# A change to a kernel

A Trainium2 kernel in Tile for eight cores. Each change is traced through the code before it is run; then its result is given, and at the end why.

## The inputs

From the reference program:

~~~python
kernel_name = 'mk_cond_seq_d1_seqx_r4_8a4a62'
~~~

The reference program's inputs, by name, type and shape, before any split over the cores:

~~~text
x: bfloat16 [16, 256, 256]
cond_1024: bfloat16 [16, 256]
L0_cond_adaln_mamba_w: bfloat16 [256, 768]
L0_cond_adaln_mamba_b: bfloat16 [768]
L0_cond_adaln_mlp_w: bfloat16 [256, 768]
L0_cond_adaln_mlp_b: bfloat16 [768]
L0_cond_mlp_w1: bfloat16 [256, 512]
L0_cond_mlp_w2: bfloat16 [256, 512]
L0_cond_mlp_w3: bfloat16 [512, 256]
L0_cond_fwd_in_w: bfloat16 [256, 1024]
L0_cond_fwd_xproj_w: bfloat16 [512, 640]
L0_cond_fwd_dt_bias: bfloat16 [512]
L0_cond_fwd_A_log: bfloat16 [512, 64]
L0_cond_fwd_D: bfloat16 [512]
L0_cond_fwd_out_w: bfloat16 [512, 256]
L0_cond_bwd_in_w: bfloat16 [256, 1024]
L0_cond_bwd_xproj_w: bfloat16 [512, 640]
L0_cond_bwd_dt_bias: bfloat16 [512]
L0_cond_bwd_A_log: bfloat16 [512, 64]
L0_cond_bwd_D: bfloat16 [512]
L0_cond_bwd_out_w: bfloat16 [512, 256]
~~~

## The kernel

This version passes the check below. Lines that stand in the diff are not repeated here, as marked.

~~~python
# ... lines 1 to 4 stand in the diff
ACTF = mybir.ActivationFunctionType
ENG = mybir.EngineType
EPS = 1e-5
PRE = "L0_cond_"
DIRS = ("fwd", "bwd")
# ... lines 10 to 16 stand in the diff
def kernel(tc, ins, outs):
# ... lines 18 to 27 stand in the diff
        ones = cp.tile([1, 128], BF, name="ones")
        nc.gpsimd.memset(IJ[:], 0.0)
        def diag(ap, n, base, step):
            nc.gpsimd.affine_select(out=ap, in_=ap, pattern=[[step, n]], compare_op=ALU.not_equal, fill=1.0, base=base, channel_multiplier=1)
        diag(IJ[:, 0, :], 128, 0, -1)
        diag(IJ[:, 1, 0:64], 64, -63, 1)
        diag(IJ[:, 1, 64:128], 64, -127, 1)
        diag(IJ[:, 2, 64:128], 64, 0, -1)
        diag(IJ[:, 2, 0:64], 64, -64, -1)
        nc.gpsimd.memset(M32[:], 0.0)
        for l in range(4):
            diag(M32[:], 32, -32 * l, -1)
        nc.gpsimd.memset(M64[:], 0.0)
# ... lines 41 to 51 stand in the diff
            dtX[d] = cp.tile([128, 8, L], BF, name=f"dtX_{d}")
            Ut[d] = cp.tile([128, 4, 512], BF, name=f"Ut_{d}")
# ... lines 54 to 65 stand in the diff
            rs = pool.tile([128, 4], F32, name=f"rs_{name}")
            xn = pool.tile([128, 4, 256], BF, name=f"xn_{name}")
            for k in range(4):
# ... lines 69 to 322 stand in the diff
        ):
            def tmisc():
                return ps2.tile([128, 512], F32, name="tmisc")
            w1 = tp.tile([128, 2, 512], BF, name="w1")
            w2 = tp.tile([128, 2, 512], BF, name="w2")
            w3 = tp.tile([128, 4, 256], BF, name="w3")
            nc.sync.dma_start(out=w1[:], in_=W["mlp_w1"].rearrange("(k p) n -> p k n", p=128))
            nc.sync.dma_start(out=w2[:], in_=W["mlp_w2"].rearrange("(k p) n -> p k n", p=128))
            nc.sync.dma_start(out=w3[:], in_=W["mlp_w3"].rearrange("(k p) n -> p k n", p=128))
            for f, d in enumerate(DIRS):
                yg[d] = tp.tile([128, 4, T], BF, name=f"yg_{d}")
                for tb in range(4):
                    ps = tmisc()
                    for dg in range(4):
                        o = ps[:, dg * 128:(dg + 1) * 128]
                        nc.tensor.matmul(o, lhsT=ysb[d][:, tb, dg * 128:(dg + 1) * 128], rhs=IJ[:, (2, 0)[f], :], start=True, stop=False)
                        nc.tensor.matmul(o, lhsT=dD[d][:, dg, :], rhs=xs[d][:, dg, tb * 128:(tb + 1) * 128], start=False, stop=True)
                    s = slice(tb * 128, (tb + 1) * 128)
                    nc.vector.tensor_tensor(out=yg[d][:, :, s], in0=ps[:].rearrange("p (g t) -> p g t", g=4), in1=sz[d][:, :, s], op=ALU.mult)
            ob = tp.tile([128, 4, 256], BF, name="ob")
            for k in range(4):
                ps = tmisc()
                for dg in range(4):
                    nc.tensor.matmul(ps[:, :256], lhsT=yg["bwd"][:, dg, k * 128:(k + 1) * 128], rhs=ow["bwd"][:, dg, :], start=(dg == 0), stop=(dg == 3))
                nc.vector.tensor_copy(out=ob[:, k, :], in_=ps[:, :256])
            x1 = tp.tile([128, 4, 256], F32, name="x1")
            for k in range(4):
                ps = tmisc()
                nc.tensor.matmul(ps[:, :256], lhsT=IJ[:, 1, :], rhs=ob[:, 3 - k, :], start=True, stop=False)
                for dg in range(4):
                    nc.tensor.matmul(ps[:, :256], lhsT=yg["fwd"][:, dg, k * 128:(k + 1) * 128], rhs=ow["fwd"][:, dg, :], start=False, stop=(dg == 3))
                nc.vector.tensor_tensor(out=x1[:, k, :], in0=ps[:, :256], in1=g1[:], op=ALU.mult)
                nc.vector.tensor_tensor(out=x1[:, k, :], in0=x1[:, k, :], in1=xt[:, k, :], op=ALU.add)
            xn2 = layernorm(tp, x1, "ln2")
            h2T = tp.tile([128, 2, 4, 128], BF, name="h2T")
            for dm in range(2):
                ps = tmisc()
                for tb in range(4):
                    nc.tensor.matmul(ps[:, tb * 128:(tb + 1) * 128], lhsT=xn2[:, tb, dm * 128:(dm + 1) * 128], rhs=IJ[:, 0, :], start=True, stop=True)
                for bp in range(2):
                    s = slice(bp * 64, bp * 64 + 64)
                    nc.vector.tensor_scalar(out=h2T[:, dm, :, s], in0=ps[:].rearrange("p (k t) -> p k t", k=4)[:, :, s], scalar1=m2[:, 2 + dm, bp:bp + 1], scalar2=m2[:, dm, bp:bp + 1], op0=ALU.mult, op1=ALU.add)
            gT = tp.tile([128, 4, T], BF, name="gT")
            for m in range(4):
                p1 = tmisc()
                for k in range(2):
                    nc.tensor.matmul(p1[:], lhsT=w1[:, k, m * 128:(m + 1) * 128], rhs=h2T[:, k].rearrange("p a b -> p (a b)"), start=(k == 0), stop=(k == 1))
                sg1 = tp.tile([128, T], BF, name="sg1", bufs=2)
                nc.scalar.activation(out=sg1[:], in_=p1[:], func=ACTF.Silu)
                p2 = tmisc()
                for k in range(2):
                    nc.tensor.matmul(p2[:], lhsT=w2[:, k, m * 128:(m + 1) * 128], rhs=h2T[:, k].rearrange("p a b -> p (a b)"), start=(k == 0), stop=(k == 1))
                nc.vector.tensor_tensor(out=gT[:, m, :], in0=p2[:], in1=sg1[:], op=ALU.mult)
            fin = tp.tile([128, 4, 256], BF, name="fin")
            for k in range(4):
                ps = tmisc()
                for m in range(4):
                    nc.tensor.matmul(ps[:, :256], lhsT=gT[:, m, k * 128:(k + 1) * 128], rhs=w3[:, m, :], start=(m == 0), stop=(m == 3))
                ft = tp.tile([128, 256], F32, name="ft", bufs=2)
                nc.vector.tensor_tensor(out=ft[:], in0=ps[:, :256], in1=g2[:], op=ALU.mult)
                nc.vector.tensor_tensor(out=fin[:, k, :], in0=ft[:], in1=x1[:, k, :], op=ALU.add)
            every = tp.tile([128, 8, 1024], BF, name="every")
            with tc.collective(replica_groups=[list(range(8))], shared_outs=[every[:]], sems=1) as cc:
                (recv,) = cc.sems
                cc.remote_dma_broadcast_einops(every[:], fin[:].rearrange("p k d -> p (k d)"), remote_sem=recv, repeat="R p f -> S p R f")
                cc.wait_inc(recv, 16, acquire=[every[:]])
            for r in range(8):
                for bp in range(2):
                    eng = (nc.sync, nc.scalar)[(r + bp) % 2]
                    eng.dma_start(out=out[2 * r + 1 - bp].rearrange("(k p) d -> p k d", p=64), in_=every[bp * 64:bp * 64 + 64, r, :].rearrange("p (k d) -> p k d", k=4))
~~~

## The check

Each version is built for the chip and then run in the instruction-level simulator with its race detector on. The run must end, and the outputs must be finite and agree with the reference within bounds. A version can fail by a data race, a semaphore race, a deadlock, NaN or inf, wrong values, a read of memory that it has not written, or a refusal by the build. The simulator fills memory that was never written with NaN and refuses most reads of bytes that still belong to an earlier tile. Tile gives a tile its slot at its first write; tiles of one tag take their slots in the order in which the code first writes them, while other ready work may be reordered; a deadlock over slots is found when the kernel is built. The race detector takes semaphore waits and drains, with what follows from them, as order. Queue order serves between TensorE's matmuls and transposes, except in the row-tile case below; on another engine it does not order a compute instruction's write after an earlier compute instruction's read, whatever the distance. It also counts as data races, when nothing orders them, two engines on one PSUM bank and 32-partition quadrant, reads included; two matmuls from different row tiles of one tiling mode into one bank and quadrant; and two Pool instructions in which different Q7 cores both read or both write the same 16 partitions, the cores being counted from each operand's start partition. A wait on an engine's compute instruction covers its earlier compute instructions. Most reads of SBUF or PSUM bytes last written under another tensor's name are refused, padding included.

## Change 1, to the kernel above

~~~diff
--- before.py
+++ after.py
@@ -1,4 +1,4 @@
-from concourse import bass, mybir
+from concourse import mybir
 BF = mybir.dt.bfloat16
 F32 = mybir.dt.float32
 ALU = mybir.AluOpType
@@ -10,7 +10,6 @@
 T = 512
 L = 256
 TC = 8
-NCH = L // TC
 def input_shard_spec():
     ax = ("core_a", "core_b", "hbm")
     return {"x": (ax, None, None), "cond_1024": (ax, None)}
@@ -18,10 +17,7 @@
     nc = tc.nc
     W = {k[len(PRE):]: v[:] for k, v in ins.items() if k.startswith(PRE)}
     x, cond, out = ins["x"][:], ins["cond_1024"][:], outs[0][:]
-    with (
-        tc.sbuf_pool(name="const", bufs=1) as cp,
-        tc.tile_pool(name="dram", bufs=1, space=bass.MemoryType.DRAM) as dp,
-    ):
+    with tc.sbuf_pool(name="const", bufs=1) as cp:
         IJ = cp.tile([128, 3, 128], BF, name="IJ")
         M32 = cp.tile([128, 32], BF, name="M32")
         M64 = cp.tile([128, 64], BF, name="M64")
@@ -41,11 +37,11 @@
         for l in range(2):
             diag(M64[:], 64, -64 * l, -1)
         nc.gpsimd.memset(ones[:], 1.0)
+        mhalf = cp.tile([128, 4], F32, name="mhalf")
+        nc.gpsimd.memset(mhalf[:], -0.5)
         xt = cp.tile([128, 4, 256], BF, name="xt")
-        for bp in range(2):
-            nc.sync.dma_start(out=xt[bp * 64:bp * 64 + 64], in_=x[1 - bp].rearrange("(k p) d -> p k d", p=64))
         ow, dD = {}, {}
-        xs, sz, dtX, Ut, Ax, dcb, yg, ysb, CT = {}, {}, {}, {}, {}, {}, {}, {}, {}
+        xs, sz, dtX, Ut, Ax, dcb, yg, ysb, CT, bc = {}, {}, {}, {}, {}, {}, {}, {}, {}, {}
         for d in DIRS:
             xs[d] = cp.tile([128, 4, T], BF, name=f"xs_{d}")
             sz[d] = cp.tile([128, 4, T], BF, name=f"sz_{d}")
@@ -54,12 +50,13 @@
             Ax[d] = cp.tile([128, 2, 8, 64], BF, name=f"Ax_{d}")
             dcb[d] = cp.tile([128, 4, 64], BF, name=f"dcb_{d}")
             CT[d] = cp.tile([128, L], BF, name=f"CT_{d}")
+            bc[d] = cp.tile([128, 4, 128], BF, name=f"bc_{d}")
             ysb[d] = cp.tile([128, 4, 512], BF, name=f"ysb_{d}")
-            nc.gpsimd.memset(Ax[d][:], 0.0)
+            dD[d] = cp.tile([128, 4, 128], BF, name=f"dD_{d}")
+            ow[d] = cp.tile([128, 4, 256], BF, name=f"ow_{d}")
         g1 = cp.tile([128, 256], F32, name="g1")
         g2 = cp.tile([128, 256], F32, name="g2")
         m2 = cp.tile([128, 4, 2], F32, name="m2")
-        bxd = dp.tile([2, 4, 2, 128, 32 * 64], BF, name="bxd")
         def layernorm(pool, src, name):
             st = pool.tile([128, 4, 6], F32, name=f"st_{name}")
             mv = pool.tile([128, 4, 2], F32, name=f"mv_{name}")
@@ -69,254 +66,346 @@
                 nc.vector.bn_stats(out=st[:, k, :], in_=src[:, k, :])
                 nc.vector.bn_aggr(out=mv[:, k, :], in_=st[:, k, :])
             nc.vector.tensor_scalar(out=rs[:], in0=mv[:, :, 1], scalar1=EPS, scalar2=None, op0=ALU.add)
-            nc.scalar.activation(out=rs[:], in_=rs[:], func=ACTF.Ln)
-            nc.scalar.activation(out=rs[:], in_=rs[:], func=ACTF.Exp, scale=-0.5)
+            nc.gpsimd.tensor_tensor(out=rs[:], in0=rs[:], in1=mhalf[:], op=ALU.pow)
             for k in range(4):
                 nc.vector.tensor_scalar(out=xn[:, k, :], in0=src[:, k, :], scalar1=mv[:, k, 0:1], scalar2=rs[:, k:k + 1], op0=ALU.subtract, op1=ALU.mult)
             return xn
+        CH = [2, 2, 4] + [TC] * (L // TC - 1)
+        CT0 = [sum(CH[:c]) for c in range(len(CH))]
+        CHUNK = [c for c, n in enumerate(CH) for _ in range(n)]
+        ORDER = [(c, f, g0, r) for c, n in enumerate(CH) for f in range(2) for g0 in range(0, 8, 16 // n) for r in range(2)]
+        Bx, E, A, Y, H, TMP, Cx = {}, {}, {}, {}, {}, {}, {}
         with (
-            tc.sbuf_pool(name="pre", bufs=1) as pp,
-            tc.psum_pool(name="psP", bufs=6) as ps0,
+            tc.sbuf_pool(name="early", bufs=1) as ep,
+            tc.psum_pool(name="psA", bufs=2) as psA,
+            tc.manual_schedule(engines={ENG.PE, ENG.DVE, ENG.Activation, ENG.Pool}),
         ):
-            def misc():
-                return ps0.tile([128, 512], F32, name="misc")
-            zero = pp.tile([128, 2048], BF, name="zero")
-            nc.vector.memset(zero[:], 0.0)
-            for di in range(2):
-                nc.gpsimd.dma_start(out=bxd[di].rearrange("a h p f -> p (a h) f"), in_=zero[:].unsqueeze(1).to_broadcast([128, 8, 2048]))
-            cT = pp.tile([128, 2, 2], BF, name="cT")
-            for k in range(2):
-                for bp in range(2):
-                    nc.scalar.dma_start(out=cT[:, k, bp:bp + 1], in_=cond[1 - bp, k * 128:(k + 1) * 128].unsqueeze(1))
-            adw, adb, inw, xpw, alog, dtb, Dk = {}, {}, {}, {}, {}, {}, {}
-            for s in ("mamba", "mlp"):
-                adw[s] = pp.tile([128, 2, 768], BF, name=f"adw_{s}")
-                nc.scalar.dma_start(out=adw[s][:], in_=W[f"adaln_{s}_w"].rearrange("(k p) n -> p k n", p=128))
-                adb[s] = pp.tile([1, 768], BF, name=f"adb_{s}")
-                nc.scalar.dma_start(out=adb[s][:], in_=W[f"adaln_{s}_b"].unsqueeze(0))
-            for d in DIRS:
-                inw[d] = pp.tile([128, 2, 1024], BF, name=f"inw_{d}")
-                nc.sync.dma_start(out=inw[d][:], in_=W[f"{d}_in_w"].rearrange("(k p) n -> p k n", p=128))
-                xpw[d] = pp.tile([128, 4, 640], BF, name=f"xpw_{d}")
-                nc.sync.dma_start(out=xpw[d][:], in_=W[f"{d}_xproj_w"].rearrange("(k p) n -> p k n", p=128))
-                alog[d] = pp.tile([128, 8, 64], BF, name=f"alog_{d}")
-                for r in range(2):
+            emitted = 0
+            def make_B(d, tb, h, lo, hi, eng):
+                if lo == 0:
+                    Bx[d, tb, h] = ep.tile([128, 32, 64], BF, name=f"Bx_{d}", bufs=2)
+                n = hi - lo
+                eng.tensor_tensor(out=Bx[d, tb, h][:, lo:hi], in0=bc[d][:, tb, 0:64].unsqueeze(1).to_broadcast([128, n, 64]), in1=M64[:, 32 * h + lo:32 * h + hi].unsqueeze(2).to_broadcast([128, n, 64]), op=ALU.mult)
+            def put_C(d, tb, h):
+                view = Cx[d, h][:].rearrange("p (t s) -> p t s", s=65)[:, :, 32 * h]
+                t0 = tb * 64 + h * 32
+                nc.gpsimd.tensor_copy(out=view, in_=CT[d][:, t0:t0 + 32])
+            def make_E(d, c, eng):
+                e = E[d, c] = ep.tile([128, 8, TC, 32], BF, name=f"E_{d}", bufs=2)
+                n, t0 = CH[c], CT0[c]
+                eng.tensor_tensor(out=e[:, :, 0:n], in0=dtX[d][:, :, t0:t0 + n].unsqueeze(3).to_broadcast([128, 8, n, 32]), in1=M32[:].unsqueeze(1).unsqueeze(1).to_broadcast([128, 8, n, 32]), op=ALU.mult)
+            def bank():
+                nonlocal emitted
+                if emitted >= len(ORDER):
+                    return
+                c, f, g0, r = ORDER[emitted]
+                emitted += 1
+                d, n = DIRS[f], CH[c]
+                G = 16 // n
+                if g0 == 0 and r == 0:
+                    A[d, c] = ep.tile([128, TC, 512], BF, name=f"A_{d}", bufs=3)
+                ag = psA.tile([128, 512], F32, name="arg")
+                R = slice(r * 64, r * 64 + 64)
+                for g in range(G):
                     for b in range(2):
-                        nc.scalar.dma_start(out=alog[d][(2 * r + b) * 32:(2 * r + b + 1) * 32], in_=W[f"{d}_A_log"].rearrange("(g r p) s -> r p g s", r=2, p=32)[r])
-                dtb[d] = pp.tile([128, 4], BF, name=f"dtb_{d}")
-                nc.scalar.dma_start(out=dtb[d][:], in_=W[f"{d}_dt_bias"].rearrange("(k p) -> p k", p=128))
-                Dk[d] = pp.tile([128, 4], BF, name=f"Dk_{d}")
-                nc.scalar.dma_start(out=Dk[d][:], in_=W[f"{d}_D"].rearrange("(k p) -> p k", p=128))
-                dD[d] = cp.tile([128, 4, 128], BF, name=f"dD_{d}")
-                ow[d] = cp.tile([128, 4, 256], BF, name=f"ow_{d}")
-                nc.sync.dma_start(out=ow[d][:], in_=W[f"{d}_out_w"].rearrange("(k p) n -> p k n", p=128))
-            def modvec(s, m):
+                        nc.tensor.matmul(ag[b * 64:b * 64 + 64, g * 32 * n:(g + 1) * 32 * n], lhsT=Ax[d][R, b, g0 + g, :], rhs=E[d, c][R, g0 + g, 0:n].rearrange("p t e -> p (t e)"), start=True, stop=True)
+                o = A[d, c][:, 0:n].rearrange("p t (g r e) -> p g t r e", g=8, r=2)[:, g0:g0 + G, :, r, :]
+                nc.scalar.activation(out=o, in_=ag[:].rearrange("p (g t e) -> p g t e", g=G, t=n), func=ACTF.Exp, scale=-1.0)
+                if g0 + G == 8 and r == 1 and c + 2 < len(CH):
+                    make_E(d, c + 2, nc.gpsimd)
+            with (
+                tc.sbuf_pool(name="pre", bufs=1) as pp,
+                tc.psum_pool(name="psP", bufs=6) as ps0,
+            ):
+                def misc():
+                    return ps0.tile([128, 512], F32, name="misc")
+                def load(eng, dst, src):
+                    eng.dma_start(out=dst, in_=src)
+                def kp(w):
+                    return w.rearrange("(k p) n -> p k n", p=128)
+                adw, inw, xpw, alog, dtb, Dk, adT, adr = {}, {}, {}, {}, {}, {}, {}, {}
+                c2 = pp.tile([2, 256], BF, name="c2")
+                for s in ("mamba", "mlp"):
+                    adw[s] = pp.tile([128, 2, 768], BF, name=f"adw_{s}")
+                    adT[s] = pp.tile([128, 4], BF, name=f"adT_{s}")
+                    adr[s] = pp.tile([1, 256], BF, name=f"adr_{s}")
+                for d in DIRS:
+                    inw[d] = pp.tile([128, 2, 1024], BF, name=f"inw_{d}")
+                    xpw[d] = pp.tile([128, 4, 640], BF, name=f"xpw_{d}")
+                    alog[d] = pp.tile([128, 4, 64], BF, name=f"alog_{d}")
+                    dtb[d] = pp.tile([128, 4], BF, name=f"dtb_{d}")
+                    Dk[d] = pp.tile([128, 4], BF, name=f"Dk_{d}")
+                load(nc.sync, xt[0:64], x[1].rearrange("(k p) d -> p k d", p=64))
+                load(nc.scalar, xt[64:128], x[0].rearrange("(k p) d -> p k d", p=64))
+                load(nc.scalar, c2[:], cond)
+                load(nc.sync, adw["mamba"][:], kp(W["adaln_mamba_w"]))
+                load(nc.scalar, adT["mamba"][:], W["adaln_mamba_b"][0:512].rearrange("(k p) -> p k", p=128))
+                for d in DIRS:
+                    load(nc.sync, alog[d][:], kp(W[f"{d}_A_log"]))
+                    load(nc.scalar, dtb[d][:], W[f"{d}_dt_bias"].rearrange("(k p) -> p k", p=128))
+                for d in DIRS:
+                    load(nc.sync, inw[d][:], kp(W[f"{d}_in_w"]))
+                for d in DIRS:
+                    load(nc.sync, xpw[d][:], kp(W[f"{d}_xproj_w"]))
+                for d in DIRS:
+                    load(nc.sync, Dk[d][:], W[f"{d}_D"].rearrange("(k p) -> p k", p=128))
+                load(nc.sync, adw["mlp"][:], kp(W["adaln_mlp_w"]))
+                load(nc.sync, adT["mlp"][:], W["adaln_mlp_b"][0:512].rearrange("(k p) -> p k", p=128))
+                for s in ("mamba", "mlp"):
+                    load(nc.sync, adr[s][:], W[f"adaln_{s}_b"][512:768].unsqueeze(0))
+                for d in DIRS:
+                    load(nc.sync, ow[d][:], kp(W[f"{d}_out_w"]))
+                wz = ysb["fwd"][:, 0, :]
+                nc.vector.memset(wz, 0.0)
                 ps = misc()
-                for c in range(4):
-                    o = ps[:, 2 * c:2 * c + 2]
-                    for k in range(2):
-                        nc.tensor.matmul(o, lhsT=adw[s][:, k, c * 128:(c + 1) * 128], rhs=cT[:, k, :], start=(k == 0), stop=False)
-                    nc.tensor.matmul(o, lhsT=adb[s][:, c * 128:(c + 1) * 128], rhs=ones[:, 0:2], start=False, stop=True)
-                pv = ps[:, 0:8].rearrange("p (c b) -> p c b", c=4)
-                nc.vector.tensor_copy(out=m[:, 0:2, :], in_=pv[:, 0:2, :])
-                nc.vector.tensor_scalar(out=m[:, 2:4, :], in0=pv[:, 2:4, :], scalar1=1.0, scalar2=None, op0=ALU.add)
-            cB = pp.tile([128, 2, 128], BF, name="cB")
-            def gate(s, g):
+                for _ in range(14):
+                    nc.tensor.matmul(ps[:], lhsT=ysb["fwd"][:, 0, 0:128], rhs=wz, start=True, stop=True)
+                S = pp.tile([128, 2, 2, 128], BF, name="S")
+                nc.gpsimd.memset(S[:], 0.0)
+                for jj in range(2):
+                    for b in range(2):
+                        nc.gpsimd.tensor_copy(out=S[:, jj, b, :].rearrange("p (r c e) -> p r c e", r=2, c=2)[:, :, b, :], in_=IJ[:, 0, jj * 64:jj * 64 + 64].rearrange("p (r e) -> p r e", r=2))
+                st = pp.tile([128, 4, 6], F32, name="st")
+                mv = pp.tile([128, 4, 2], F32, name="mv")
+                rs = pp.tile([128, 4], F32, name="rs")
+                xn = pp.tile([128, 4, 256], BF, name="xn")
+                for k in range(4):
+                    nc.vector.bn_stats(out=st[:, k, :], in_=xt[:, k, :])
+                    nc.vector.bn_aggr(out=mv[:, k, :], in_=st[:, k, :])
+                nc.vector.tensor_scalar(out=rs[:], in0=mv[:, :, 1], scalar1=EPS, scalar2=None, op0=ALU.add)
+                nc.gpsimd.tensor_tensor(out=rs[:], in0=rs[:], in1=mhalf[:], op=ALU.pow)
+                cT = pp.tile([128, 2, 2], BF, name="cT")
+                cB = pp.tile([128, 2, 2, 64], BF, name="cB")
                 ps = misc()
                 for k in range(2):
-                    nc.tensor.matmul(ps[:, :256], lhsT=cB[:, k, :], rhs=adw[s][:, k, 512:768], start=(k == 0), stop=False)
-                nc.tensor.matmul(ps[:, :256], lhsT=ones[:], rhs=adb[s][:, 512:768], start=False, stop=True)
-                nc.vector.tensor_copy(out=g[:], in_=ps[:, :256])
-            m1 = pp.tile([128, 4, 2], F32, name="m1")
-            modvec("mamba", m1)
-            xn = layernorm(pp, xt, "ln1")
-            hT = {d: pp.tile([128, 2, 4, 2, 64], BF, name=f"hT_{d}") for d in DIRS}
-            for tb in range(4):
-                for dm in range(2):
-                    ps = misc()
-                    nc.tensor.matmul(ps[:, :256], lhsT=xn[:, tb, dm * 128:(dm + 1) * 128], rhs=IJ[:, 0:2, :].rearrange("p a b -> p (a b)"), start=True, stop=True)
-                    for f, d in enumerate(DIRS):
-                        for bp in range(2):
-                            nc.vector.tensor_scalar(out=hT[d][:, dm, (tb, 3 - tb)[f], bp, :], in0=ps[:, f * 128 + bp * 64:f * 128 + bp * 64 + 64], scalar1=m1[:, 2 + dm, bp:bp + 1], scalar2=m1[:, dm, bp:bp + 1], op0=ALU.mult, op1=ALU.add)
-            for d in DIRS:
-                for m in range(8):
+                    nc.tensor.matmul(ps[:, 2 * k:2 * k + 2], lhsT=c2[:, k * 128:(k + 1) * 128], rhs=IJ[0:2, 2, 64:66], start=True, stop=True)
+                for bp in range(2):
+                    nc.vector.tensor_copy(out=cT[:, :, bp], in_=ps[:, 0:4].rearrange("p (k b) -> p k b", k=2)[:, :, 1 - bp])
+                def modvec(s, m):
+                    ps = misc()
+                    for c in range(4):
+                        o = ps[:, 2 * c:2 * c + 2]
+                        for k in range(2):
+                            nc.tensor.matmul(o, lhsT=adw[s][:, k, c * 128:(c + 1) * 128], rhs=cT[:, k, :], start=(k == 0), stop=(k == 1))
+                    pv = ps[:, 0:8].rearrange("p (c b) -> p c b", c=4)
+                    nc.vector.tensor_tensor(out=m[:], in0=pv, in1=adT[s][:].unsqueeze(2).to_broadcast([128, 4, 2]), op=ALU.add)
+                    nc.vector.tensor_scalar(out=m[:, 2:4, :], in0=m[:, 2:4, :], scalar1=1.0, scalar2=None, op0=ALU.add)
+                def gate(s, g):
+                    ps = misc()
+                    for k in range(2):
+                        nc.tensor.matmul(ps[:, :256], lhsT=cB[:, k].rearrange("p b i -> p (b i)"), rhs=adw[s][:, k, 512:768], start=(k == 0), stop=False)
+                    nc.tensor.matmul(ps[:, :256], lhsT=ones[:], rhs=adr[s][:], start=False, stop=True)
+                    nc.scalar.activation(out=g[:], in_=ps[:, :256], func=ACTF.Copy)
+                def inproj(d, m, silu):
                     ps = misc()
                     for k in range(2):
                         nc.tensor.matmul(ps[:], lhsT=inw[d][:, k, m * 128:(m + 1) * 128], rhs=hT[d][:, k].rearrange("p a b t -> p (a b t)"), start=(k == 0), stop=(k == 1))
-                    nc.scalar.activation(out=(xs if m < 4 else sz)[d][:, m % 4, :], in_=ps[:], func=ACTF.Silu)
-            for di, d in enumerate(DIRS):
-                u = pp.tile([128, 4, T], BF, name=f"u_{d}")
-                dt = pp.tile([128, 4, T], BF, name=f"dt_{d}")
-                for m in range(4):
+                    if silu:
+                        nc.scalar.activation(out=xs[d][:, m, :], in_=ps[:], func=ACTF.Silu)
+                    else:
+                        nc.vector.tensor_copy(out=sz[d][:, m - 4, :], in_=ps[:])
+                u = {d: pp.tile([128, 4, T], BF, name=f"u_{d}") for d in DIRS}
+                dt = {d: pp.tile([128, 4, T], BF, name=f"dt_{d}") for d in DIRS}
+                Ae = {d: pp.tile([128, 4, 64], BF, name=f"Ae_{d}") for d in DIRS}
+                def softplus(d, m):
                     ps = misc()
                     for k in range(4):
                         nc.tensor.matmul(ps[:], lhsT=xpw[d][:, k, m * 128:(m + 1) * 128], rhs=xs[d][:, k, :], start=(k == 0), stop=(k == 3))
-                    v = pp.tile([128, T], F32, name="v", bufs=2)
-                    nc.vector.tensor_scalar(out=v[:], in0=ps[:], scalar1=dtb[d][:, m:m + 1], scalar2=30.0, op0=ALU.add, op1=ALU.min)
-                    nc.scalar.activation(out=v[:], in_=v[:], func=ACTF.Exp)
-                    nc.scalar.activation(out=v[:], in_=v[:], func=ACTF.Ln, bias=1.0)
-                    nc.vector.scalar_tensor_tensor(out=dt[:, m, :], in0=ps[:], scalar=dtb[d][:, m:m + 1], in1=v[:], op0=ALU.add, op1=ALU.max)
-                    nc.vector.tensor_tensor(out=u[:, m, :], in0=dt[:, m, :], in1=xs[d][:, m, :], op=ALU.mult)
+                    nc.scalar.activation(out=dt[d][:, m, :], in_=ps[:], func=ACTF.Softplus, bias=dtbf[d][:, m:m + 1])
+                    nc.gpsimd.tensor_tensor(out=u[d][:, m, :], in0=dt[d][:, m, :], in1=xs[d][:, m, :], op=ALU.mult)
+                def permute(d, dg):
+                    ps = misc()
+                    tok = dt[d][:, dg, :].rearrange("p (k b i) -> p k b i", k=4, b=2)
                     for jj in range(2):
-                        for r in range(2):
-                            for b in range(2):
-                                nc.sync.dma_start(
-                                    out=dtX[d][(2 * r + b) * 32:(2 * r + b + 1) * 32, 2 * m + jj].rearrange("p (k i) -> p k i", k=4),
-                                    in_=dt[(2 * jj + r) * 32:(2 * jj + r + 1) * 32, m].rearrange("p (k b i) -> p k b i", k=4, b=2)[:, :, 1 - b, :])
-                bc = pp.tile([128, 4, 128], BF, name=f"bc_{d}")
-                ps = misc()
-                for tb in range(4):
-                    for k in range(4):
-                        nc.tensor.matmul(ps[:, tb * 128:(tb + 1) * 128], lhsT=xs[d][:, k, tb * 128:(tb + 1) * 128], rhs=xpw[d][:, k, 512:640], start=(k == 0), stop=(k == 3))
-                nc.vector.tensor_copy(out=bc[:].rearrange("p a b -> p (a b)"), in_=ps[:])
-                for bp in range(2):
+                        for b in range(2):
+                            nc.tensor.matmul(ps[:, jj * 256:(jj + 1) * 256], lhsT=S[:, jj, b, :], rhs=tok[:, :, 1 - b, :], start=(b == 0), stop=(b == 1))
+                    o = dtX[d][:, 2 * dg:2 * dg + 2, :].rearrange("p g t -> p (g t)")
+                    nc.vector.tensor_copy(out=o, in_=ps[:])
+                def spread_A(d):
+                    nc.scalar.activation(out=Ae[d][:], in_=alog[d][:], func=ACTF.Exp)
+                    for b in range(2):
+                        ps = misc()
+                        for jj in range(2):
+                            nc.tensor.matmul(ps[:, jj * 256:(jj + 1) * 256], lhsT=S[:, jj, b, :], rhs=Ae[d][:].rearrange("p g s -> p (g s)"), start=True, stop=True)
+                        nc.scalar.activation(out=Ax[d][:, b].rearrange("p (g j) s -> p j g s", j=2), in_=ps[:].rearrange("p (j g s) -> p j g s", j=2, g=4), func=ACTF.Copy)
+                def bc_tok(d):
+                    ps = misc()
+                    for tb in range(4):
+                        for k in range(4):
+                            nc.tensor.matmul(ps[:, tb * 128:(tb + 1) * 128], lhsT=xs[d][:, k, tb * 128:(tb + 1) * 128], rhs=xpw[d][:, k, 512:640], start=(k == 0), stop=(k == 3))
+                    nc.vector.tensor_copy(out=bc[d][:].rearrange("p a b -> p (a b)"), in_=ps[:])
+                def c_state(d):
+                    ps = misc()
+                    for b in range(2):
+                        for k in range(4):
+                            nc.tensor.matmul(ps[b * 64:(b + 1) * 64, 0:L], lhsT=xpw[d][:, k, 576:640], rhs=xs[d][:, k, :].rearrange("p (k b i) -> p k b i", k=4, b=2)[:, :, 1 - b, :], start=(k == 0), stop=(k == 3))
+                    nc.vector.tensor_copy(out=CT[d][:], in_=ps[:, 0:L])
+                def u_tok(d, tb, act=True):
+                    ps = misc()
+                    for m in range(4):
+                        nc.tensor.matmul(ps[:, m * 128:(m + 1) * 128], lhsT=u[d][:, m, tb * 128:(tb + 1) * 128], rhs=IJ[:, 0, :], start=True, stop=True)
+                    if act:
+                        nc.scalar.activation(out=Ut[d][:, tb, :], in_=ps[:], func=ACTF.Copy)
+                    else:
+                        nc.vector.tensor_copy(out=Ut[d][:, tb, :], in_=ps[:])
+                def cb_diag(d):
+                    prod = ysb[d][:, 1, :].bitcast(F32).rearrange("p (k s) -> p k s", k=4)
+                    cb = pp.tile([128, 4], F32, name="cb")
+                    nc.vector.tensor_tensor(out=prod, in0=bc[d][:, :, 0:64], in1=bc[d][:, :, 64:128], op=ALU.mult)
+                    nc.vector.tensor_reduce(out=cb[:], in_=prod, axis=mybir.AxisListType.X, op=ALU.add)
+                    nc.vector.tensor_tensor(out=dcb[d][:], in0=M64[:].unsqueeze(1).to_broadcast([128, 4, 64]), in1=cb[:].unsqueeze(2).to_broadcast([128, 4, 64]), op=ALU.mult)
+                for f, d in enumerate(DIRS):
+                    spread_A(d)
+                for d in DIRS:
                     for h in range(2):
-                        p0 = bp * 64 + h * 32
+                        Cx[d, h] = ep.tile([128, 32 * 65], BF, name=f"Cx_{d}{h}")
+                        nc.gpsimd.memset(Cx[d, h][:], 0.0)
+                m1 = pp.tile([128, 4, 2], F32, name="m1")
+                dtbf = {}
+                for d in DIRS:
+                    dtbf[d] = pp.tile([128, 4], F32, name=f"dtbf_{d}")
+                    nc.vector.tensor_copy(out=dtbf[d][:], in_=dtb[d][:])
+                modvec("mamba", m1)
+                hT = {d: pp.tile([128, 2, 4, 2, 64], BF, name=f"hT_{d}") for d in DIRS}
+                for k in range(4):
+                    nc.vector.tensor_scalar(out=xn[:, k, :], in0=xt[:, k, :], scalar1=mv[:, k, 0:1], scalar2=rs[:, k:k + 1], op0=ALU.subtract, op1=ALU.mult)
+                for f, d in enumerate(DIRS):
+                    for dm in range(2):
+                        ps = misc()
                         for tb in range(4):
-                            dst = bxd[di, tb, h, p0:p0 + 32, 0:64]
-                            dst = bass.AP(dst.tensor, dst.offset, [[32 * 64 + 64, 32], [1, 64]])
-                            nc.sync.dma_start(out=dst, in_=bc[p0:p0 + 32, tb, 0:64])
-                prod = pp.tile([128, 4, 64], F32, name="prod")
-                cb = pp.tile([128, 4], F32, name="cb")
-                nc.vector.tensor_tensor(out=prod[:], in0=bc[:, :, 0:64], in1=bc[:, :, 64:128], op=ALU.mult)
-                nc.vector.tensor_reduce(out=cb[:], in_=prod[:], axis=mybir.AxisListType.X, op=ALU.add)
-                for tb in range(4):
-                    nc.vector.tensor_scalar(out=dcb[d][:, tb, :], in0=M64[:], scalar1=cb[:, tb:tb + 1], scalar2=None, op0=ALU.mult)
-                ps = misc()
-                for b in range(2):
-                    for k in range(4):
-                        nc.tensor.matmul(ps[b * 64:(b + 1) * 64, 0:L], lhsT=xpw[d][:, k, 576:640], rhs=xs[d][:, k, :].rearrange("p (k b i) -> p k b i", k=4, b=2)[:, :, 1 - b, :], start=(k == 0), stop=(k == 3))
-                nc.vector.tensor_copy(out=CT[d][:], in_=ps[:, 0:L])
-                for tb in range(4):
-                    ps = misc()
+                            o = (tb, 3 - tb)[f]
+                            nc.tensor.matmul(ps[:, o * 128:(o + 1) * 128], lhsT=xn[:, tb, dm * 128:(dm + 1) * 128], rhs=IJ[:, f, :], start=True, stop=True)
+                        for bp in range(2):
+                            o = hT[d][:, dm, :, bp, :]
+                            i_ = ps[:].rearrange("p (k b i) -> p k b i", k=4, b=2)[:, :, bp, :]
+                            if bp == 0:
+                                nc.vector.tensor_scalar(out=o, in0=i_, scalar1=m1[:, 2 + dm, bp:bp + 1], scalar2=m1[:, dm, bp:bp + 1], op0=ALU.mult, op1=ALU.add)
+                            else:
+                                nc.scalar.activation(out=o, in_=i_, func=ACTF.Identity, scale=m1[:, 2 + dm, bp:bp + 1], bias=m1[:, dm, bp:bp + 1])
+                for d in DIRS:
                     for m in range(4):
-                        nc.tensor.matmul(ps[:, m * 128:(m + 1) * 128], lhsT=u[:, m, tb * 128:(tb + 1) * 128], rhs=IJ[:, 0, :], start=True, stop=True)
-                    nc.vector.tensor_copy(out=Ut[d][:, tb, :], in_=ps[:])
-                Ae = pp.tile([128, 8, 64], BF, name="Ae")
-                nc.scalar.activation(out=Ae[:], in_=alog[d][:], func=ACTF.Exp)
-                for r in range(2):
+                        inproj(d, m, True)
+                for m in range(4):
+                    softplus("fwd", m)
+                bc_tok("fwd")
+                for m in range(4):
+                    softplus("bwd", m)
+                    permute("fwd", m)
+                make_E("fwd", 0, nc.vector)
+                bc_tok("bwd")
+                for m in range(4):
+                    permute("bwd", m)
+                make_E("bwd", 0, nc.vector)
+                for _ in range(4):
+                    bank()
+                for d in DIRS:
+                    make_B(d, 0, 0, 0, 8, nc.vector)
+                    u_tok(d, 0, False)
+                for d in DIRS:
+                    c_state(d)
+                for d in DIRS:
+                    make_E(d, 1, nc.vector)
+                for _ in range(4):
+                    bank()
+                for d in DIRS:
+                    cb_diag(d)
+                for d in DIRS:
+                    make_B(d, 0, 0, 8, 32, nc.gpsimd)
+                    for h in range(2):
+                        put_C(d, 0, h)
+                for tb in range(1, 4):
+                    for d in DIRS:
+                        u_tok(d, tb, d == "fwd")
+                        bank()
+                for m in range(4, 8):
+                    for d in DIRS:
+                        inproj(d, m, False)
+                    if m < 6:
+                        bank()
+                nc.gpsimd.tensor_copy(out=cB[:], in_=cT[:].unsqueeze(3).to_broadcast([128, 2, 2, 64]))
+                gate("mamba", g1)
+                gate("mlp", g2)
+                modvec("mlp", m2)
+                for d in DIRS:
+                    make_B(d, 0, 1, 0, 32, nc.gpsimd)
+                    nc.gpsimd.tensor_tensor(out=dD[d][:], in0=IJ[:, 0:1, :].to_broadcast([128, 4, 128]), in1=Dk[d][:].unsqueeze(2).to_broadcast([128, 4, 128]), op=ALU.mult)
+            with (
+                tc.sbuf_pool(name="scan", bufs=1, reuse_waits="tile") as sp,
+                tc.psum_pool(name="psS", bufs=2, reuse_waits="tile") as ps1,
+            ):
+                def outer(d, t):
+                    H[d, t] = ps1.tile([128, 512], F32, name=f"H_{d}")
+                    tb, tt = divmod(t, 64)
+                    h, i = divmod(tt, 32)
                     for b in range(2):
-                        q = slice((2 * r + b) * 32, (2 * r + b + 1) * 32)
-                        nc.vector.tensor_copy(out=Ax[d][q, b], in_=Ae[q])
-                for dg in range(4):
-                    nc.vector.tensor_scalar(out=dD[d][:, dg, :], in0=IJ[:, 0, :], scalar1=Dk[d][:, dg:dg + 1], scalar2=None, op0=ALU.mult)
-            nc.vector.tensor_copy(out=cB[:].rearrange("p k (b i) -> p k b i", b=2), in_=cT[:].unsqueeze(3).to_broadcast([128, 2, 2, 64]))
-            gate("mamba", g1)
-            gate("mlp", g2)
-            modvec("mlp", m2)
-        with (
-            tc.sbuf_pool(name="scan", bufs=1, reuse_waits="tile") as sp,
-            tc.psum_pool(name="psS", bufs=2, reuse_waits="tile") as ps1,
-        ):
-            Cx = {}
-            for d in DIRS:
-                for h in range(2):
-                    Cx[d, h] = sp.tile([128, 32 * 65], BF, name=f"Cx_{d}{h}")
-                    nc.vector.memset(Cx[d, h][:], 0.0)
-            Bx, E, A, Y, H, TMP = {}, {}, {}, {}, {}, {}
-            def load_half(d, tb, h):
-                Bx[d, tb, h] = sp.tile([128, 32, 64], BF, name=f"Bx_{d}", bufs=2)
-                nc.sync.dma_start(out=Bx[d, tb, h][:].rearrange("p t s -> p (t s)"), in_=bxd[DIRS.index(d), tb, h])
-                view = Cx[d, h][:].rearrange("p (t s) -> p t s", s=65)[:, :, 32 * h]
-                t0 = tb * 64 + h * 32
-                nc.vector.tensor_copy(out=view, in_=CT[d][:, t0:t0 + 32])
-            def make_E(d, c):
-                e = sp.tile([128, 8, TC, 32], BF, name=f"E_{d}", bufs=2)
-                E[d, c] = e
-                eng = nc.vector if c == 0 else nc.gpsimd
-                eng.tensor_tensor(out=e[:], in0=dtX[d][:, :, c * TC:(c + 1) * TC].unsqueeze(3).to_broadcast([128, 8, TC, 32]), in1=M32[:].unsqueeze(1).unsqueeze(1).to_broadcast([128, 8, TC, 32]), op=ALU.mult)
-            def bank(k):
-                d = DIRS[k % 2]
-                c, j = divmod(k // 2, 8)
-                q, r = divmod(j, 2)
-                if c >= NCH:
-                    return
-                if j == 0:
-                    A[d, c] = sp.tile([128, TC, 512], BF, name=f"A_{d}", bufs=3)
-                ag = ps1.tile([128, 512], F32, name="arg")
-                R = slice(r * 64, r * 64 + 64)
-                for g in range(2):
-                    for b in range(2):
-                        nc.tensor.matmul(ag[b * 64:b * 64 + 64, g * 256:(g + 1) * 256], lhsT=Ax[d][R, b, 2 * q + g, :], rhs=E[d, c][R, 2 * q + g].rearrange("p t e -> p (t e)"), start=True, stop=True)
-                o = A[d, c][:].rearrange("p t (g r e) -> p g t r e", g=8, r=2)[:, 2 * q:2 * q + 2, :, r, :]
-                nc.scalar.activation(out=o, in_=ag[:].rearrange("p (g t e) -> p g t e", g=2, t=TC), func=ACTF.Exp, scale=-1.0)
-                if j == 7 and c + 2 < NCH:
-                    make_E(d, c + 2)
-            def outer(d, t):
-                H[d, t] = ps1.tile([128, 512], F32, name=f"H_{d}")
-                tb, tt = divmod(t, 64)
-                h, i = divmod(tt, 32)
-                for b in range(2):
-                    q = slice((1 - b) * 64, (1 - b) * 64 + 64)
-                    nc.tensor.matmul(H[d, t][b * 64:b * 64 + 64, :], lhsT=Bx[d, tb, h][q, i, :], rhs=Ut[d][q, tb, :], start=True, stop=(t == 0))
-            def cbterm(d, tb):
-                Y[d, tb] = ps1.tile([128, 512], F32, name=f"Y_{d}", bufs=1)
-                for b in range(2):
-                    q = slice((1 - b) * 64, (1 - b) * 64 + 64)
-                    p = b ^ (d == "bwd")
-                    nc.tensor.matmul(Y[d, tb][p * 64:p * 64 + 64, :], lhsT=dcb[d][q, tb, :], rhs=Ut[d][q, tb, :], start=True, stop=False)
-            def cterm(d, t):
-                tb, tt = divmod(t, 64)
-                h, i = divmod(tt, 32)
-                sw = d == "bwd"
-                if t > 0:
-                    for b in range(2):
-                        q = slice(b * 64, b * 64 + 64)
-                        p = b ^ sw
-                        nc.tensor.matmul(Y[d, tb][p * 64:p * 64 + 64, :], lhsT=Cx[d, h][q, i * 64:(i + 1) * 64], rhs=TMP.pop((d, t, b))[q, :], start=False, stop=(tt == 63))
-                if tt == 63:
-                    nc.scalar.activation(out=ysb[d][:, tb, :], in_=Y[d, tb][:], func=ACTF.Copy)
-                if tt % 32 == 31 and tb + 1 < 4:
-                    load_half(d, tb + 1, h)
-            LEAD = 28
-            with tc.manual_schedule(engines={ENG.PE, ENG.DVE, ENG.Activation, ENG.Pool}):
-                for d in DIRS:
-                    make_E(d, 0)
-                for d in DIRS:
-                    make_E(d, 1)
-                for d in DIRS:
-                    for h in range(2):
-                        load_half(d, 0, h)
-                for k in range(LEAD):
-                    bank(k)
-                pend = {d: [] for d in DIRS}
-                hold = {d: 3 for d in DIRS}
-                for d in DIRS:
-                    cbterm(d, 0)
-                    outer(d, 1)
-                    outer(d, 0)
-                def drain(d, n):
-                    if hold[d] > 0:
-                        hold[d] -= 1
-                        if hold[d] == 3 and pend[d]:
-                            cbterm(d, pend[d][0] // 64)
+                        q = slice((1 - b) * 64, (1 - b) * 64 + 64)
+                        nc.tensor.matmul(H[d, t][b * 64:b * 64 + 64, :], lhsT=Bx[d, tb, h][q, i, :], rhs=Ut[d][q, tb, :], start=True, stop=(t == 0))
+                def cbterm(tb):
+                    for f, d in enumerate(DIRS):
+                        Y[d, tb] = ps1.tile([128, 512], F32, name=f"Y_{d}", bufs=1)
+                        for b in range(2):
+                            q = slice((1 - b) * 64, (1 - b) * 64 + 64)
+                            p = b ^ f
+                            nc.tensor.matmul(Y[d, tb][p * 64:p * 64 + 64, :], lhsT=dcb[d][q, tb, :], rhs=Ut[d][q, tb, :], start=True, stop=False)
+                def cterm(t, b):
+                    tb, tt = divmod(t, 64)
+                    h, i = divmod(tt, 32)
+                    q = slice(b * 64, b * 64 + 64)
+                    for f, d in enumerate(DIRS):
+                        p = b ^ f
+                        nc.tensor.matmul(Y[d, tb][p * 64:p * 64 + 64, :], lhsT=Cx[d, h][q, i * 64:(i + 1) * 64], rhs=TMP[d, t][q, :], start=False, stop=(tt == 63))
+                    if b == 1:
                         return
-                    for _ in range(n):
-                        if not pend[d]:
+                    if tt == 63:
+                        for d in DIRS:
+                            nc.scalar.activation(out=ysb[d][:, tb, :], in_=Y[d, tb][:], func=ACTF.Copy)
+                    if tt % 32 == 31 and tb + 1 < 4:
+                        for d in DIRS:
+                            make_B(d, tb + 1, h, 0, 32, nc.gpsimd)
+                            put_C(d, tb + 1, h)
+                LEAD = 4
+                cbterm(0)
+                for t in (1, 0):
+                    for d in DIRS:
+                        outer(d, t)
+                pend = [(t, b) for t in range(1, L) for b in (1, 0)]
+                hold = 4
+                def drain(t):
+                    nonlocal hold
+                    if hold > 0:
+                        hold -= 1
+                        if hold == 4:
+                            cbterm(pend[0][0] // 64)
+                        return
+                    for _ in range(2 if pend and pend[0][0] < t - 1 else 1):
+                        if not pend or pend[0][0] >= t:
                             return
-                        t = pend[d].pop(0)
-                        cterm(d, t)
-                        if t % 64 == 63:
-                            hold[d] = 5
+                        ct, b = pend.pop(0)
+                        cterm(ct, b)
+                        if ct % 64 == 63 and b == 0:
+                            hold = 8
                             return
                 for t in range(1, L):
                     for f, d in enumerate(DIRS):
-                        tmp = sp.tile([128, 512], BF, name=f"tmp_{d}", bufs=10)
-                        c, i = divmod(t, TC)
+                        tmp = TMP[d, t] = sp.tile([128, 512], BF, name=f"tmp_{d}", bufs=8)
+                        c = CHUNK[t]
+                        i = t - CT0[c]
                         nc.vector.tensor_tensor(out=tmp[:], in0=H[d, t - 1][:], in1=A[d, c][:, i, :], op=ALU.mult)
-                        TMP[d, t, 0] = TMP[d, t, 1] = tmp
                         if t + 1 < L:
                             if t + 2 < L:
                                 outer(d, t + 1)
                             for b in range(2):
                                 q = slice(b * 64, b * 64 + 64)
                                 nc.tensor.matmul(H[d, t][q, :], lhsT=IJ[q, 0, b * 64:b * 64 + 64], rhs=tmp[q, :], start=False, stop=True)
-                        bank(LEAD + 2 * t + f - 2)
-                        drain(d, 2 if len(pend[d]) > 1 else 1)
-                        pend[d].append(t)
-                for _ in range(9):
-                    for d in DIRS:
-                        drain(d, 2)
+                        drain(t)
+                        need = 2 * CT0[min(CHUNK[t] + 1, len(CH) - 1)]
+                        for _ in range(2 if emitted < need + LEAD else 1):
+                            if emitted < len(ORDER) and ORDER[emitted][0] <= CHUNK[max(t - 2, 0)] + 2:
+                                bank()
+                while pend:
+                    drain(L + 1)
+                for d in DIRS:
+                    nc.scalar.activation(out=sz[d][:], in_=sz[d][:], func=ACTF.Silu)
         with (
             tc.sbuf_pool(name="tail", bufs=1, reuse_waits="tile") as tp,
             tc.psum_pool(name="psT", bufs=6, reuse_waits="tile") as ps2,
~~~

### Trace

1. Hunks in order.
   - The `bass` import, `NCH` and the DRAM pool with its tile `bxd` go.
   - `mhalf` is added. `xt` is loaded later. `bc`, `dD` and `ow` move to `cp`. The `Ax` memset goes.
   - `layernorm` uses a Pool `pow`.
   - New chunk tables `CH`, `CT0`, `CHUNK`, `ORDER`. New pool `early` holds Bx (2 bufs per direction), E (2), A (3), Cx. `psA` has 2 banks.
   - `pre`/`psP` (6 banks) now sits inside one manual schedule. `S` matmuls replace the permuting DMAs, Softplus replaces Exp/Ln, and 16-odd `bank()` calls are mixed in.
   - `scan`/`psS`: H 2+2 and Y 1+1 banks. `cterm` covers both directions, one `pend` and `hold` are shared, and `LEAD = 4` with a `need` rule issues the remaining banks. Silu on `sz` comes last.

2. PSUM: psA 2 + psP 6 = 8, then psA 2 + psS 6 = 8. It fits.

3. SBUF, bytes per partition, small tiles rounded to 32.
   - cp: 768+64+128+256+32+2048 = 3296; per direction 4×4096 (xs, sz, dtX, Ut) + 2048 + 512 + 512 + 1024 + 4096 + 1024 + 2048 = 27648, twice 55296; g1, g2, m2 2080. Total 60672.
   - early: Bx 16384, E 16384, A 49152, Cx 16640. Total 98560.
   - pre: c2 512, adw 6144, adT 64, adr 1024, inw 8192, xpw 10240, alog 1024, dtb and Dk 128, S 1024, st/mv/rs 160, xn 2048, cT 32, cB 512, u and dt 16384, Ae 1024, cb/m1/dtbf 128, hT 4096. Total 52736.
   - Sum 211968. The Trainium skill's SBUF page gives about 208 KiB usable, that is 212992. About 1 KiB is left, so it fits narrowly.

4. Is the permutation by `S` right? `S[p,jj,b,(r,c=b,e)]` is 1 at p = 64jj+32r+e, so output partition (2r+b)·32+e receives dt row 64jj+32r+e of tokens 1−b. That is the removed DMA's mapping. `spread_A` gives zero rows where c≠b, so all of `Ax` is written and the memset is not missed. `c2` times the 2×2 identity at `IJ[0:2, 2, 64:66]` gives cond transposed.

5. New operands. Pool works only on SBUF (`mhalf`, `cB`, `dD`, `u`, `make_B`, `put_C`). Each DVE operation with a PSUM input has only one. The Trainium skill does not say whether Pool takes `pow` or whether Softplus is in a table set; neither is settled here.

6. Could row tiles collide? `cbterm` writes half p from rows (1−b), `cterm` from rows b. At `hold == 4` `cbterm` is issued, and four more calls pass before a `cterm`. By the third of those calls an identity matmul has waited for a `tmp` that waited for an identity issued after `cbterm`, so the order holds. `outer(t)` against the identity into H[t]: tmp(t) waits for identity(t−1), which follows outer(t). For the first trip `for t in (1, 0)` puts outer(0) last, and tmp(1) waits for it.

7. E slots: `bank()` for chunk 0 makes E[2] before `make_E(d, 1, nc.vector)` runs. E[2] takes the second slot, E[1] waits for E[0], which chunk 0's matmuls release; those are earlier in every queue. No cycle follows.

8. Does the pre phase overrun A's three slots? `ORDER` holds 4 entries for chunk 0, 4 for chunk 1, 8 for chunk 2 (n=4, g0 in 0,4), then 16 per chunk (8 fwd, then 8 bwd). Pre calls: 4 + 4 + 6 (`u_tok` loop) + 2 (`m < 6`) = 16. Exactly chunks 0 to 2 are issued, and A[·,3] is left to the scan, so ACT is not blocked ahead of `gate`.

9. Are chunk 3's banks issued before they are read? `CT0` = 0, 2, 4, 8, 16…; `CHUNK[8]` = 3, so t=8 reads row 0 of `A[d, 3]`, all 512 columns. Entries 16–23 write fwd, 24–31 write bwd.
   - t=1: ORDER[16][0]=3 against CHUNK[0]+2=2, no bank. t=2 and 3 are the same.
   - t=4: CHUNK[2]+2=3 admits it. `need = 2 * CT0[3]` = 16, plus LEAD 20. fwd: 16<20, two banks, 18. bwd: 18<20, two, 20.
   - t=5: 20<20 is false, one per call: 21, 22. t=6: 23, 24. t=7: 25, 26.
   - t=8 fwd: its `tmp` needs entries up to 23, present. Afterwards need=32, 26<36, two banks: 28.
   - t=8 bwd: `tensor_tensor(... in1=A[d, c][:, i, :])` reads `A["bwd", 3][:, 0, :]` while only entries 24–27 (g 0–3, both r) have been issued. Entries 28–31 (columns 256–511) come after the read.

10. Could another line close it? `bank()` is called nowhere else in the scan. The dictionary entry exists, created by entry 24 at t=7, so Python raises nothing. Dependency tracking only orders the later Exps after this read. The tile occupies the slot of an earlier `A_bwd` tile, A[bwd,0], released after t=1, so columns 256–511 of row 0 still carry that tile's bytes.

11. Later chunks: emitted reaches 36 at t=10 and 47 after t=15. At t=16 fwd 47<52 gives 49, covering bwd's 48. Only the ramp fails.

12. Bx and Cx: `make_B` for tb+1 follows cterm(31) or cterm(63), after the outers that used the slot and before the outer that needs the new one. `put_C` follows the reads of its Cx. The tail sees `sz` after Silu.

13. Weighing: the short lead at t=8 is fixed by program order and met on every schedule. The unsettled Softplus, `pow` and narrow SBUF margin are only possible build refusals. The forecast is a refused read of bytes in A[bwd,3] that this tile never wrote.

Verdict before the run: it reads memory that it has not written, or goes out of bounds (chance of passing: 4 in 100).

### Result

The version read memory that it had not written, or went out of bounds.

~~~text
concourse.bass_interp.WorkerFailure: Worker process crashed during simulation: 1 (exit code 1), 2 (exit code 1), 3 (exit code 1), 4 (exit code 1), 5 (exit code 1), 6 (exit code 1), 7 (exit code 1), 8 (exit code 1)
Worker 1 raised RuntimeError: Attempt to read data for sbuf tensor A_bwd_1101 (id: 113) accessed memory that's potentially conflicting with
- A_bwd_558 (line 106, id: 80)
(The other workers' errors are in this exception's `raised`, and on stderr.)
~~~

## Trying a fix

Step 9 found it: A_bwd_1101 is A["bwd", 3], read at t=8 before entries 28–31, and A_bwd_558 the earlier tile whose bytes remain. With the chunk table unchanged, a repair must issue 32 entries before that read. `LEAD = 4` sets the ramp; the slot-protecting admission test can stay.

~~~diff
--- before.py
+++ after.py
@@ -364,5 +364,5 @@
                             make_B(d, tb + 1, h, 0, 32, nc.gpsimd)
                             put_C(d, tb + 1, h)
-                LEAD = 4
+                LEAD = 16
                 cbterm(0)
                 for t in (1, 0):
~~~

With `LEAD = 16` the threshold at t=4 to 7 is 32, so eight calls issue two banks each: 20, 24, 28, 32. Both directions of chunk 3 are complete before t=8. Later chunks only gain lead, and the admission test still waits for a freed A slot. SBUF and PSUM totals do not change. The remaining risk is a race or wrong values later than t=8, hidden so far; build refusals are already excluded. Chance of passing: 88 in 100.

The patched version passed the check.

The pass confirms that `LEAD = 16` closes the refused read; the patched version was not run on a chip. The patch cures the fault and gives up the one-bank pace at t=5 to 7; `CHUNK[t] + 2` in `need` would serve by count. Two forecast phrases need correction. "build refusals are already excluded" held for the failing version alone. "the admission test still waits" is wrong: it only skips a call, and Tile makes the slot wait.

## Why change 1 failed

The rule is that every bank of a tile must be issued, in program order, before the first multiply that reads it: Tile does not move a later write ahead of an earlier read. Before the change 28 banks were issued ahead of the scan, then one per call with both directions interleaved, so each eight-step chunk was complete in time.

The result on a chip would be wrong too (not run): by the code, program order puts the read before the writes, so it would multiply by stale decay.

The trace in hindsight. The forecast was right. Step 9 decided it, and step 10 foresaw the reuse of an earlier tile's slot. One step is false, without bearing on the forecast: step 1 says that `dD` and `ow` move to `cp`, but both were `cp.tile` tiles before the change, and of the three only `bc` moves there. The failing run reached simulation, so the build accepted the roughly 1 KiB of spare SBUF in step 3 and the `pow` and Softplus left open in step 5. The patched version keeps those lines and passed, which settles their values within the check's bounds and bears out the row-tile order argued in step 6. The message does not name the columns or the instruction, so t=8 and columns 256–511 remain likely, from the code.

To carry over. When a change issues the pieces of a tile a few per loop trip, with uneven chunk sizes, count the pieces issued before the first read of each chunk, for each direction separately, and include the start gate as well as the pace.
